# A change to a kernel

A Trainium2 kernel in Tile for eight cores. Each change is traced through the code before it is run; then its result is given, and at the end why.

## The inputs

From the reference program:

~~~python
kernel_name = 'mk_xattn_ffn_d1_seqx_r4_9a0e3e'
~~~

The reference program's inputs, by name, type and shape, before any split over the cores:

~~~text
x: bfloat16 [1, 2048, 256]
ctx_512: bfloat16 [1, 1601, 128]
L0_xattn_Wq: bfloat16 [256, 256]
L0_xattn_Wkv: bfloat16 [512, 128]
L0_xattn_Wo: bfloat16 [256, 256]
L0_ffn_kernel_router_DE: bfloat16 [256, 8]
L0_ffn_kernel_gating_EDF: bfloat16 [8, 256, 512]
L0_ffn_kernel_up_EDF: bfloat16 [8, 256, 512]
L0_ffn_kernel_down_EFD: bfloat16 [8, 512, 256]
~~~

## The kernel

This version passes the check below.

~~~python
import contextlib
import numpy as np
import concourse.bass as bass
from concourse import mybir
from concourse.masks import make_identity
from concourse.kernels.custom_comms.mesh import tile_mesh_allgather_device
F32 = mybir.dt.float32
BF = mybir.dt.bfloat16
ACT = mybir.ActivationFunctionType
ALU = mybir.AluOpType
T = 256
QB = 64
NB = T // QB
S = 1601
NJ = 12
E = 8
FF = 512
def input_shard_spec():
    return {"x": (None, ("core_a", "core_b", "hbm"), None)}
def _consts():
    c = np.zeros((128, 436), np.float32)
    p = np.arange(128)
    c[:, 0] = (p // 16) % 2 == 0
    c[:, 1] = (p // 16) % 2 == 1
    for h in range(8):
        c[:, 2 + h] = p // 16 == h
        c[:, 18 + 8 + h] = p // 16 == h
    for h in range(16):
        c[h, 34 + h % 2] = 1.0
        a = 164 + (h // 2) * 34 + (h % 2) * 17
        c[h, a:a + 17] = 1.0
    c[:, 36:164] = np.eye(128)
    return c
class _Buf:
    def __init__(self, pool):
        self.pool, self.users, self.left, self.t = pool, [], 0, None
class _Op:
    def __init__(self, eng, dur, fn, deps, p, acq, use, t):
        self.eng, self.dur, self.fn, self.p, self.acq, self.use, self.t = eng, dur, fn, p, acq, use, t
        self.deps = [d for d in deps if d is not None]
        self.outs, self.n, self.ready, self.end = [], len(self.deps), t, None
class _Sched:
    LAT = {("PE", "PE"): 0, ("DVE", "DVE"): 127, ("ACT", "ACT"): 30}
    def __init__(self, caps):
        self.caps, self.ops = dict(caps), []
    def op(self, eng, dur, fn, *deps, p=0.0, acq=None, use=(), t=0):
        o = _Op(eng, dur, fn, deps, p, acq, list(use), t)
        for d in o.deps:
            d.outs.append(o)
        for bf in o.use + ([acq] if acq else []):
            bf.users.append(o)
            bf.left += 1
        self.ops.append(o)
        return o
    def run(self):
        free = dict.fromkeys(("PE", "ACT", "DVE", "POOL"), 0)
        wait = {e: [o for o in self.ops if o.eng == e and o.n == 0] for e in free}
        now, running, order, todo = 0, [], [], len(self.ops)
        while todo or running:
            for e in free:
                if free[e] > now:
                    continue
                best = None
                for o in wait[e]:
                    if o.ready <= now and (o.acq is None or self.caps[o.acq.pool] > 0):
                        if best is None or o.p < best.p:
                            best = o
                if best is None:
                    continue
                wait[e].remove(best)
                if best.acq is not None:
                    self.caps[best.acq.pool] -= 1
                d = best.dur * (1.6 if e == "PE" and now < 7000 else 1)
                best.end = free[e] = now + d
                running.append(best)
                order.append(best)
                todo -= 1
            nxt = [o.end for o in running] + [o.ready for e in free for o in wait[e] if o.ready > now]
            assert nxt, "no operation can start"
            now = min(nxt)
            for o in [o for o in running if o.end <= now]:
                running.remove(o)
                for bf in o.use + ([o.acq] if o.acq else []):
                    bf.left -= 1
                    if bf.left == 0:
                        self.caps[bf.pool] += 1
                for c in o.outs:
                    c.n -= 1
                    c.ready = max(c.ready, o.end + self.LAT.get((o.eng, c.eng), 100))
                    if c.n == 0:
                        wait[c.eng].append(c)
        return order
def kernel(tc, ins, outs):
    nc = tc.nc
    x_d = ins["x"][0]
    z_d = ins["ctx_512"][0]
    wq_d, wkv_d, wo_d = ins["L0_xattn_Wq"], ins["L0_xattn_Wkv"], ins["L0_xattn_Wo"]
    wr_d = ins["L0_ffn_kernel_router_DE"]
    wg_d, wu_d, wd_d = (ins["L0_ffn_kernel_gating_EDF"], ins["L0_ffn_kernel_up_EDF"],
                        ins["L0_ffn_kernel_down_EFD"])
    out_d = outs[0][0]
    const_d = nc.inline_tensor(_consts(), name="kconsts")
    with contextlib.ExitStack() as st:
        cp = st.enter_context(tc.sbuf_pool(name="cp", bufs=1))
        wk = st.enter_context(tc.sbuf_pool(name="wk", bufs=2))
        ptp = st.enter_context(tc.sbuf_pool(name="ptp", bufs=12))
        ps_s = st.enter_context(tc.psum_pool(name="ps_s", bufs=2))
        ps_o = st.enter_context(tc.psum_pool(name="ps_o", bufs=1))
        ps_g = st.enter_context(tc.psum_pool(name="ps_g", bufs=2))
        ps_d = st.enter_context(tc.psum_pool(name="ps_d", bufs=1))
        ET = mybir.EngineType
        ordered = st.enter_context(contextlib.ExitStack())
        ordered.enter_context(tc.manual_schedule(engines={ET.PE, ET.Activation, ET.DVE}))
        sch = _Sched({"s": 2, "g": 2, "o": 1, "d": 1, "pt": 11})
        cur = [sch]
        def op(*a, **k):
            return cur[0].op(*a, **k)
        cst = cp.tile([128, 436], F32, name="cst")
        x_sb = cp.tile([128, 2, 256], BF, name="x_sb")
        z_sb = cp.tile([128, 13, 128], BF, name="z_sb")
        z64 = cp.tile([128, 128], BF, name="z64")
        wkv_sb = cp.tile([128, 4, 128], BF, name="wkv_sb")
        wq_sb = cp.tile([128, 2, 256], BF, name="wq_sb")
        wo_sb = cp.tile([128, 2, 256], BF, name="wo_sb")
        xr = x_d.rearrange("(t p) d -> p t d", p=128)
        wkvr = wkv_d.rearrange("(o p) l -> p o l", p=128)
        nc.sync.dma_start(out=x_sb[:, 0], in_=xr[:, 0])
        nc.scalar.dma_start(out=wkv_sb[:, 0], in_=wkvr[:, 0])
        nc.sync.dma_start(out=z_sb[:, 0:4, :], in_=z_d[0:512, :].rearrange("(p j) l -> p j l", p=128))
        nc.scalar.dma_start(out=wq_sb[:], in_=wq_d.rearrange("(o p) i -> p o i", p=128))
        nc.sync.dma_start(out=cst[:, 0:36], in_=const_d[:, 0:36])
        nc.sync.dma_start(out=z_sb[:, 4:12, :], in_=z_d[512:1536, :].rearrange("(p j) l -> p j l", p=128))
        nc.sync.dma_start(out=wkv_sb[:, 1:4], in_=wkvr[:, 1:4])
        nc.sync.dma_start(out=x_sb[:, 1], in_=xr[:, 1])
        nc.sync.dma_start(out=z64[0:64, :], in_=z_d[1536:1600, :])
        nc.sync.dma_start(out=z64[64:128, :], in_=z_d[1536:1600, :])
        nc.sync.dma_start(out=z_sb[0:1, 12, :], in_=z_d[1600:1601, :])
        nc.sync.dma_start(out=cst[:, 36:436], in_=const_d[:, 36:436])
        nc.sync.dma_start(out=wo_sb[:], in_=wo_d.rearrange("(o p) i -> p o i", p=128))
        x_res = cp.tile([64, NB, 256], BF, name="x_res")
        nc.sync.dma_start(out=x_res[:], in_=x_d.rearrange("(b p) d -> p b d", p=64))
        wr_b = cp.tile([128, 2, 8], BF, name="wr_b")
        nc.sync.dma_start(out=wr_b[:], in_=wr_d.rearrange("(k p) e -> p k e", p=128))
        wg = cp.tile([128, E, 2, FF], BF, name="wg")
        wu = cp.tile([128, E, 2, FF], BF, name="wu")
        wd = cp.tile([128, E, 4, 256], BF, name="wd")
        for e in range(E):
            nc.sync.dma_start(out=wg[:, e], in_=wg_d[e].rearrange("(k p) f -> p k f", p=128))
            nc.sync.dma_start(out=wu[:, e], in_=wu_d[e].rearrange("(k p) f -> p k f", p=128))
            nc.sync.dma_start(out=wd[:, e], in_=wd_d[e].rearrange("(f p) d -> p f d", p=128))
        vcopy = nc.vector.tensor_copy
        acopy = nc.scalar.copy
        def gbuf(shape, dt, name):
            return ps_g.tile(shape, dt, name=name, tag="g")
        def pe_evac(name, shape, dt, mm, evs, *deps, dur, p, t=0, pool="g", pe_p=None):
            bf = _Buf(pool)
            def go():
                bf.t = gbuf(shape, dt, name)
                mm(bf.t)
            m = op("PE", dur, go, *deps, p=p if pe_p is None else pe_p, acq=bf, t=t)
            return [op(e, d, (lambda f=f: f(bf.t)), m, p=pp, use=[bf]) for e, d, f, pp in evs]
        zz = cp.tile([128, 512], BF, name="zz")
        identb = cp.tile([128, 128], BF, name="identb")
        ident = cst[:, 36:164]
        nhalf = cp.tile([128, 2], F32, name="nhalf")
        onesb = cp.tile([128, 128], BF, name="onesb")
        tb = cp.tile([1, 1], F32, name="tb")
        V = cp.tile([128, NJ, 16, 17], BF, name="V")
        VL = cp.tile([128, 4, 2, 34], BF, name="VL")
        v1r = cp.tile([1, 16, 17], BF, name="v1r")
        Qp = [cp.tile([128, 2, T], BF, name=f"Qp{u}") for u in range(2)]
        Qz = [cp.tile([128, 4, 2, T], BF, name=f"Qz{u}") for u in range(2)]
        wr = cp.tile([128, 2, 8], F32, name="wr")
        o_zz = op("DVE", 280, lambda: nc.vector.memset(zz[:], 0.0), p=-9)
        op("ACT", 1400, lambda: nc.scalar.activation(tb[:], zz[0:1, 0:1], ACT.Exp), o_zz, p=-9, t=1400)
        o_id = op("POOL", 1700, lambda: make_identity(nc, identb[:]), p=-9)
        o_c = op("POOL", 170, lambda: (nc.gpsimd.memset(nhalf[:], -0.5), nc.gpsimd.memset(onesb[:], 1.0)), p=-8)
        o_qz0 = op("DVE", 1080, lambda: nc.vector.memset(Qz[0][:], 0.0), p=-8)
        def warm(n):
            dum = ps_d.tile([128, 512], F32, name="dum", tag="d")
            for _ in range(n):
                nc.tensor.matmul(dum[:], zz[:, 0:128], zz[:])
        op("PE", 1320, lambda: warm(5), o_zz, p=-9)
        xn = cp.tile([128, 2, 256], BF, name="xn")
        def ln1(t, arr, p):
            st1 = cp.tile([128, 6], F32, name=f"st1{t}")
            mv1 = cp.tile([128, 2], F32, name=f"mv1{t}")
            ve1 = cp.tile([128, 1], F32, name=f"ve1{t}")
            rs1 = cp.tile([128, 1], F32, name=f"rs1{t}")
            def f():
                nc.vector.bn_stats(st1[:], x_sb[:, t, :])
                nc.vector.bn_aggr(mv1[:], st1[:])
                nc.vector.tensor_scalar(ve1[:], mv1[:, 1:2], 1e-5, None, ALU.add)
            a = op("DVE", 740, f, p=p, t=arr)
            b = op("POOL", 505, lambda: nc.gpsimd.tensor_tensor(rs1[:], ve1[:], nhalf[:, 0:1], ALU.pow), a, o_c, p=-5)
            return op("DVE", 256, lambda: nc.vector.tensor_scalar(
                xn[:, t, :], x_sb[:, t, :], mv1[:, 0:1], rs1[:], ALU.subtract, ALU.mult), b, p=p)
        wkvT = cp.tile([128, 512], BF, name="wkvT")
        wqT = cp.tile([128, 2, 256], BF, name="wqT")
        zT = cp.tile([128, 13 * 128], BF, name="zT")
        zT1 = cp.tile([128, 1], BF, name="zT1")
        KT = [cp.tile([128, 13 * 128], BF, name=f"KT{u}") for u in range(2)]
        K1 = [cp.tile([128, 1], F32, name=f"K1{u}") for u in range(2)]
        xnT = cp.tile([128, 2, 256], BF, name="xnT")
        def tr4(src, n):
            def mm(ps):
                for i in range(n):
                    nc.tensor.transpose(ps[:, i * 128:(i + 1) * 128], src(i), identb[:])
            return mm
        def ztrans(c, eng, p, t):
            cp_ = acopy if eng == "ACT" else vcopy
            return pe_evac("pz", [128, 512], BF, tr4(lambda i: z_sb[:, 4 * c + i, :], 4),
                           [(eng, 478 if eng == "ACT" else 331, lambda ps: cp_(zT[:, c * 512:(c + 1) * 512], ps[:]), p)],
                           o_id, dur=264, p=p, t=t)[0]
        def kproj(u, c, eng, p, *deps):
            cp_ = acopy if eng == "ACT" else vcopy
            def mm(ps):
                nc.tensor.matmul(ps[:], wkvT[:, u * 128:(u + 1) * 128], zT[:, c * 512:(c + 1) * 512])
            return pe_evac("pk", [128, 512], F32, mm,
                           [(eng, 478 if eng == "ACT" else 598, lambda ps: cp_(KT[u][:, c * 512:(c + 1) * 512], ps[:]), p)],
                           *deps, dur=263, p=p)[0]
        def vproj(j0, p, *deps):
            def mm(ps):
                for i in range(2):
                    nc.tensor.matmul(ps[:, i, :], zT[:, (j0 + i) * 128:(j0 + i + 1) * 128], wkvT[:, 256:512])
            return pe_evac("pv", [128, 2, 256], F32, mm,
                           [("DVE", 598, lambda ps: vcopy(V[:, j0:j0 + 2, :, 0:16],
                                                          ps[:].rearrange("p i (h d) -> p i h d", d=16)), p)],
                           *deps, dur=263, p=p)[0]
        def xtrans(t, p, *deps):
            def mm(ps):
                for k in range(2):
                    nc.tensor.transpose(ps[:, k, :], xn[:, t, k * 128:(k + 1) * 128], identb[:])
            return pe_evac("px", [128, 2, 128], BF, mm,
                           [("DVE", 198, lambda ps: vcopy(xnT[:, :, t * 128:(t + 1) * 128], ps[:]), p)],
                           *deps, dur=132, p=p)[0]
        o_qz1 = op("POOL", 1735, lambda: nc.gpsimd.memset(Qz[1][:], 0.0), p=3)
        def qproj(u, t, p, *deps):
            ts = slice(t * 128, (t + 1) * 128)
            def mm(ps):
                for k in range(2):
                    nc.tensor.matmul(ps[:], wqT[:, k, u * 128:(u + 1) * 128], xnT[:, k, ts],
                                     start=(k == 0), stop=(k == 1))
            def ev(ps):
                for par in range(2):
                    nc.vector.tensor_scalar(Qp[u][:, par, ts], ps[:], cst[:, par:par + 1], None, ALU.mult)
            q = pe_evac("pqq", [128, 128], F32, mm, [("DVE", 516, ev, p)], *deps, dur=132, p=p)[0]
            def z():
                for g in range(4):
                    rs = slice(32 * g, 32 * g + 32)
                    nc.gpsimd.tensor_copy(Qz[u][rs, g, :, ts], Qp[u][rs, :, ts])
            return q, op("POOL", 1344, z, q, o_qz1 if u else o_qz0, p=t)
        J = -7.0
        o_xn0 = ln1(0, 2200, J)
        o_wk0 = pe_evac("pw", [128, 128], BF, tr4(lambda i: wkv_sb[:, 0, :], 1),
                        [("ACT", 158, lambda ps: acopy(wkvT[:, 0:128], ps[:]), J)], o_id, dur=66, p=J, t=2720)[0]
        o_z = [ztrans(0, "ACT", J, 3200)]
        o_xt0 = xtrans(0, J, o_xn0)
        def wq_mm(ps):
            for k in range(2):
                for o in range(2):
                    nc.tensor.transpose(ps[:, k, o * 128:(o + 1) * 128], wq_sb[:, o, k * 128:(k + 1) * 128], identb[:])
        o_wq = pe_evac("pq", [128, 2, 256], BF, wq_mm, [("DVE", 331, lambda ps: vcopy(wqT[:], ps[:]), J)],
                       o_id, dur=264, p=J, t=3650)[0]
        o_k = {(0, 0): kproj(0, 0, "ACT", J, o_wk0, o_z[0])}
        o_q = {(0, 0): qproj(0, 0, J, o_wq, o_xt0)}
        o_z.append(ztrans(1, "ACT", J + 1, 4700))
        jp = iter(range(1, 100))
        def nj():
            return 1 + next(jp) * 0.01
        o_k[0, 1] = kproj(0, 1, "DVE", J + 1, o_wk0, o_z[1])
        o_wkr = pe_evac("pwr", [128, 384], BF, tr4(lambda i: wkv_sb[:, i + 1, :], 3),
                        [("DVE", 265, lambda ps: vcopy(wkvT[:, 128:512], ps[:]), nj())], o_id, dur=198, p=nj(), t=5150)[0]
        o_z.append(ztrans(2, "DVE", nj(), 4700))
        o_k[0, 2] = kproj(0, 2, "DVE", nj(), o_wk0, o_z[2])
        o_q[1, 0] = qproj(1, 0, nj(), o_wq, o_xt0)
        o_k[1, 0] = kproj(1, 0, "DVE", nj(), o_wkr, o_z[0])
        o_v = {}
        o_v[0] = vproj(0, nj(), o_wkr, o_z[0])
        o_v[2] = vproj(2, nj(), o_wkr, o_z[0])
        o_k[1, 1] = kproj(1, 1, "DVE", nj(), o_wkr, o_z[1])
        o_v[4] = vproj(4, nj(), o_wkr, o_z[1])
        o_v[6] = vproj(6, nj(), o_wkr, o_z[1])
        o_k[1, 2] = kproj(1, 2, "DVE", nj(), o_wkr, o_z[2])
        o_v[8] = vproj(8, nj(), o_wkr, o_z[2])
        o_v[10] = vproj(10, nj(), o_wkr, o_z[2])
        o_vm = op("POOL", 848, lambda: nc.gpsimd.memset(V[:, :, :, 16:17], 1.0), p=1)
        def vlm():
            nc.gpsimd.memset(VL[:], 0.0)
            nc.gpsimd.memset(VL[0:64, :, 0, :].rearrange("p g (a c) -> p g a c", a=2)[:, :, :, 16:17], 1.0)
            nc.gpsimd.memset(VL[64:128, :, 1, :].rearrange("p g (a c) -> p g a c", a=2)[:, :, :, 16:17], 1.0)
            nc.gpsimd.memset(v1r[:], 1.0)
        o_vl = op("POOL", 600, vlm, p=2)
        o_wr = op("POOL", 136, lambda: nc.gpsimd.tensor_copy(wr[:], wr_b[:]), p=4, t=8200)
        woT = cp.tile([128, 2, 256], BF, name="woT")
        o_wo = []
        for o in range(2):
            wops = [cp.tile([128, 8, 16], BF, name=f"wop{o}{par}") for par in range(2)]
            def wcp(o=o, wops=wops):
                for par in range(2):
                    nc.gpsimd.tensor_copy(
                        wops[par][:], wo_sb[:, o, :].rearrange("p (r a d) -> p r a d", a=2, d=16)[:, :, par, :])
            c = op("POOL", 460, wcp, p=5, t=7700)
            def womm(ps, wops=wops):
                for par in range(2):
                    nc.tensor.transpose(ps[:, par, :], wops[par][:].rearrange("p r d -> p (r d)"), identb[:])
            o_wo.append(pe_evac("pw2", [128, 2, 128], BF, womm,
                                [("DVE", 198, lambda ps, o=o: vcopy(woT[:, :, o * 128:(o + 1) * 128], ps[:]), 3)],
                                c, o_id, dur=132, p=3)[0])
        V1 = cp.tile([16, 272], BF, name="V1")
        P1 = cp.tile([16, NB, 2, QB], BF, name="P1")
        kbs = [cp.tile([128, 16], BF, name=f"kb{u}") for u in range(2)]
        def lt_mm(ps):
            nc.tensor.transpose(ps[:, 0:128], z64[:], identb[:])
            nc.tensor.transpose(ps[:, 128:129], z_sb[0:1, 12, :], identb[0:1, 0:1])
        def lt_ev(ps):
            vcopy(zT[:, 1536:1664], ps[:, 0:128])
            vcopy(zT1[:], ps[:, 128:129])
        o_lt = pe_evac("pz3", [128, 256], BF, lt_mm, [("DVE", 200, lt_ev, nj())], o_id, dur=176, p=nj(), t=6300)[0]
        o_lk = []
        for u in range(2):
            def lk_mm(ps, u=u):
                nc.tensor.matmul(ps[:, 0:64], wkvT[:, u * 128:(u + 1) * 128], zT[:, 1536:1600])
                nc.tensor.matmul(ps[:, 64:65], wkvT[:, u * 128:(u + 1) * 128], zT1[:])
            def lk_ev(ps, u=u):
                vcopy(KT[u][:, 1536:1600], ps[:, 0:64])
                vcopy(K1[u][:], ps[:, 64:65])
                nc.vector.tensor_scalar(kbs[u][:], cst[:, 2 + 16 * u:18 + 16 * u], K1[u][:], None, ALU.mult)
            o_lk.append(pe_evac("pk3", [128, 65], F32, lk_mm, [("DVE", 470, lk_ev, nj())], o_lt, o_wkr, dur=70, p=nj())[0])
        def lv_mm(ps):
            nc.tensor.matmul(ps[:], zT[:, 1536:1664], wkvT[:, 256:512])
        def lv_ev(ps):
            for u in range(2):
                sl = slice(64 * u, 64 * u + 64)
                for a in range(2):
                    vcopy(VL[sl, :, u, 17 * a:17 * a + 16],
                          ps[sl, 128 * u:128 * u + 128].rearrange("p (g a d) -> p g a d", a=2, d=16)[:, :, a, :])
        o_lv = pe_evac("pv3", [128, 256], F32, lv_mm, [("DVE", 520, lv_ev, nj())], o_lt, o_wkr, o_vl, dur=131, p=nj())[0]
        o_v1r = pe_evac("pv1", [1, 256], F32, lambda ps: nc.tensor.matmul(ps[:], zT1[:], wkvT[:, 256:512]),
                        [("DVE", 390, lambda ps: vcopy(v1r[:, :, 0:16], ps[:].rearrange("p (h d) -> p h d", d=16)), nj())],
                        o_lt, o_wkr, o_vl, dur=180, p=nj())[0]
        o_v1 = pe_evac("pv1b", [16, 272], F32,
                       lambda ps: nc.tensor.matmul(ps[:], onesb[0:1, 0:16], v1r[:].rearrange("p h d -> p (h d)")),
                       [("DVE", 400, lambda ps: nc.vector.tensor_tensor(V1[:], ps[:], cst[0:16, 164:436], ALU.mult), 3)],
                       o_v1r, o_c, dur=200, p=3)[0]
        o_xt1 = xtrans(1, 3, ln1(1, 5600, 3))
        for u in range(2):
            o_q[u, 1] = qproj(u, 1, 3, o_wq, o_xt1)
        p1 = cp.tile([16, T], F32, name="p1")
        def k1_mm(ps):
            n = 0
            for u in range(2):
                for par in range(2):
                    nc.tensor.matmul(ps[:], kbs[u][:], Qp[u][:, par, :], start=(n == 0), stop=(n == 3))
                    n += 1
        o_p1e = pe_evac("ps1", [16, 256], F32, k1_mm,
                        [("ACT", 264, lambda ps: nc.scalar.activation(p1[:], ps[:], ACT.Exp, scale=0.25), 0)],
                        *o_lk, *[o_q[u, t][0] for u in range(2) for t in range(2)], dur=540, p=3)[0]
        def p1_ev():
            for par in range(2):
                nc.vector.tensor_scalar(P1[:, :, par, :], p1[:].rearrange("p (b q) -> p b q", b=NB),
                                        cst[0:16, 34 + par:35 + par], None, ALU.mult)
        o_p1 = op("DVE", 400, p1_ev, o_p1e, p=3)
        slots = [(b, s) for b in range(NB) for s in range(25)]
        banks = [(k, g) for k in range(25) for g in (0, 2, 1, 3)]
        tiles = [banks[i:i + 2] for i in range(0, 100, 2)]
        N_T = len(tiles)
        def scores(tl, mode, ps):
            for i in range(4):
                for bi, (k, g) in enumerate(tl):
                    b, s = slots[4 * k + i]
                    rows = {32: slice(32 * g, 32 * g + 32), 64: slice(64 * (g // 2), 64 * (g // 2) + 64),
                            128: slice(0, 128)}[mode]
                    r0 = rows.start
                    cols = slice(b * QB, (b + 1) * QB)
                    for u, keys, po in ([(s // 12, slice(s % 12 * 128, s % 12 * 128 + 128), 0)] if s < 24 else
                                        [(0, slice(1536, 1600), 0), (1, slice(1536, 1600), 64)]):
                        rhs = Qp[u][rows, :, cols] if mode == 32 else Qz[u][rows, g, :, cols]
                        nk = keys.stop - keys.start
                        nc.tensor.matmul(ps[po:po + nk, bi, i], KT[u][rows, keys], rhs, tile_position=(r0, po))
        o_exp, b_pt = [], []
        for ti, tl in enumerate(tiles):
            mode = 32 if ti < 4 else (128 if 13 <= ti < 22 else 64)
            bs, bp = _Buf("s"), _Buf("pt")
            deps, left = set(), 0
            for k, g in tl:
                for i in range(4):
                    b, s = slots[4 * k + i]
                    for u in ([s // 12] if s < 24 else [0, 1]):
                        q = o_q[u, b // 2]
                        deps |= {q[0] if mode == 32 else q[1], o_k[u, s % 12 // 4] if s < 24 else o_lk[u]}
                    left += s == 24
            def go(tl=tl, mode=mode, bs=bs):
                bs.t = ps_s.tile([128, 2, 4, 2, 64], F32, name="ps", tag="s")
                scores(tl, mode, bs.t)
            so = op("PE", (528 if mode == 128 else 373) + 55 * left, go, *deps, p=0 + ti * 0.001, acq=bs)
            def ex(bs=bs, bp=bp):
                bp.t = ptp.tile([128, 2, 4, 128], BF, name="ptile")
                nc.scalar.activation(bp.t[:].rearrange("p a b c -> p (a b c)"),
                                     bs.t[:].rearrange("p a b c d -> p (a b c d)"), ACT.Exp, scale=0.25)
            o_exp.append(op("ACT", 904, ex, so, p=2 + ti * 0.001, acq=bp, use=[bs]))
            b_pt.append(bp)
        o_bufs = [_Buf("o") for _ in range(NB)]
        o_av = {b: [] for b in range(NB)}
        for ti, tl in enumerate(tiles):
            per = {}
            for bi, (k, g) in enumerate(tl):
                for i in range(4):
                    b, s = slots[4 * k + i]
                    per.setdefault(b, []).append((s, g, bi, i))
            for b, items in per.items():
                deps = {o_exp[ti], o_vm}
                for s, g, bi, i in items:
                    deps.add(o_lv if s == 24 else o_v[s % 12 // 2 * 2])
                first = not o_av[b]
                def go(b=b, items=items, ti=ti, first=first):
                    if first:
                        o_bufs[b].t = ps_o.tile([128, 8, 34], F32, name="o_ps", tag="o")
                    o = o_bufs[b].t
                    for s, g, bi, i in items:
                        pslot = b_pt[ti].t[:, bi, i, :]
                        if s < 24:
                            u, j = divmod(s, 12)
                            pr = 4 * u + g
                            nc.tensor.matmul(o[:, pr, :], pslot,
                                             V[:, j, 2 * pr:2 * pr + 2, :].rearrange("p a c -> p (a c)"),
                                             start=first, stop=False, skip_group_check=True)
                            first = False
                        else:
                            nc.tensor.matmul(o[:].rearrange("p (u g) c -> p u g c", u=2)[:, :, g, :], pslot,
                                             VL[:, g, :, :], start=False, stop=False, skip_group_check=True)
                o_av[b].append(op("PE", 26 * len(items), go, *deps, *o_av[b][:1], p=20 + ti * 0.01,
                                  acq=o_bufs[b] if first else None,
                                  use=[b_pt[ti]] + ([] if first else [o_bufs[b]])))
        every = [cp.tile([64, 8, 258 if b == NB - 1 else 256], BF, name=f"every{b}") for b in range(NB)]
        rall = cp.tile([128, NB, 8], F32, name="rall")
        rcl = cp.tile([128, NB * 8], F32, name="rcl")
        rok = cp.tile([128, NB * 8], BF, name="rok")
        nok = cp.tile([64, 1], F32, name="nok")
        C = -3.0
        def chain(b, o_in=None):
            last = b == NB - 1
            t_ = {}
            def wt(name, shape, dt, bufs=2):
                if name not in t_:
                    t_[name] = wk.tile(shape, dt, name=name, bufs=bufs)
                return t_[name]
            def fin_o():
                nc.tensor.matmul(o_bufs[b].t[:].rearrange("p r c -> p (r c)"), P1[:, b].rearrange("p a q -> p (a q)"),
                                 V1[:], start=False, stop=True, skip_group_check=True)
            x = o_in or op("PE", 140, fin_o, *o_av[b], o_p1, o_v1, p=C, use=[o_bufs[b]])
            def norm():
                r, on, o = rall[:, b], wt("on", [128, 8, 16], F32), o_bufs[b].t
                for a in range(2):
                    sl = slice(64 * a, 64 * a + 64)
                    nc.vector.reciprocal(r[sl, :], o[sl, :, 17 * a + 16])
                for a in range(2):
                    sl = slice(64 * a, 64 * a + 64)
                    nc.vector.tensor_tensor(on[sl, :, :], o[sl, :, 17 * a:17 * a + 16],
                                            r[sl, :].unsqueeze(2).to_broadcast([64, 8, 16]), ALU.mult)
            x = op("DVE", 680, norm, x, p=C, use=[o_bufs[b]])
            fl = None
            if last and o_in is None:
                rf = rall[:].rearrange("p b r -> p (b r)")
                def safe():
                    nc.vector.tensor_scalar(rcl[:], rf, 1e-20, 1e20, ALU.max, ALU.min)
                    nc.vector.tensor_tensor(rok[:], rcl[:], rf, ALU.is_equal)
                fl = op("DVE", 330, safe, x, p=4)
                fl = pe_evac("pfl", [64, NB * 8], F32, lambda ps: nc.tensor.matmul(ps[:], onesb[:, 0:64], rok[:]),
                             [("DVE", 130, lambda ps: nc.vector.tensor_reduce(
                                 nok[:], ps[:], mybir.AxisListType.X, ALU.add), 1)], fl, dur=90, p=1)[0]
            def pt_mm(ps):
                nc.tensor.transpose(ps[:], t_["on"][:].rearrange("p r d -> p (r d)"), ident)
            def pt_ev(ps):
                oT = wt("oT", [128, 2, 128], BF)
                vcopy(oT[:, 0, :], ps[:])
                nc.vector.tensor_tensor(oT[:, 1, :], ps[:], oT[:, 0, :], ALU.subtract)
            x = pe_evac("pt", [128, 128], F32, pt_mm, [("DVE", 527, pt_ev, C)], x, dur=131, p=C)[0]
            def wo_mm(ps):
                n = 0
                for hl in range(2):
                    for a in range(2):
                        nc.tensor.matmul(ps[:], t_["oT"][:, hl, 64 * a:64 * a + 64], woT[:, a, :],
                                         start=(n == 0), stop=(n == 3))
                        n += 1
            def wo_ev(ps):
                x1 = wt("x1", [64, 256], F32, 4)
                st2, mv2, ve2 = wt("st2", [64, 6], F32), wt("mv2", [64, 2], F32), wt("ve2", [64, 1], F32)
                nc.vector.tensor_tensor(x1[:], ps[:], x_res[:, b, :], ALU.add)
                nc.vector.bn_stats(st2[:], x1[:])
                nc.vector.bn_aggr(mv2[:], st2[:])
                nc.vector.tensor_scalar(ve2[:], mv2[:, 1:2], 1e-5, None, ALU.add)
            x = pe_evac("pw3", [64, 256], F32, wo_mm, [("DVE", 1200, wo_ev, C)], x, *o_wo, dur=530, p=C)[0]
            x = op("POOL", 505, lambda: nc.gpsimd.tensor_tensor(
                wt("rs2", [64, 1], F32)[:], t_["ve2"][:], nhalf[0:64, 0:1], ALU.pow), x, o_c, p=C)
            x = op("DVE", 323, lambda: nc.vector.tensor_scalar(
                wt("xn2", [64, 256], F32)[:], t_["x1"][:], t_["mv2"][:, 0:1], t_["rs2"][:], ALU.subtract, ALU.mult), x, p=C)
            def px_mm(ps):
                for k in range(2):
                    nc.tensor.transpose(ps[:, k, :], t_["xn2"][:, k * 128:(k + 1) * 128], cst[0:64, 36:100])
            x, xb = pe_evac("px2", [128, 2, 64], F32, px_mm,
                            [("DVE", 198, lambda ps: vcopy(wt("xT", [128, 2, 64], F32)[:], ps[:]), C - 0.1),
                             ("DVE", 198, lambda ps: vcopy(wt("xTb", [128, 2, 64], BF, 4)[:], ps[:]), C)],
                            x, dur=132, p=C)
            def pr_mm(ps):
                for k in range(2):
                    nc.tensor.matmul(ps[:], t_["xT"][:, k, :], wr[:, k, :], start=(k == 0), stop=(k == 1))
            def r1(ps):
                nc.vector.max(wt("m8", [64, 8], F32)[:], ps[:])
                nc.vector.tensor_scalar(wt("nm", [64, 1], F32)[:], t_["m8"][:, 0:1], -0.5, None, ALU.mult)
                vcopy(wt("lg", [64, 8], F32)[:], ps[:])
            x = pe_evac("pr", [64, 8], F32, pr_mm, [("DVE", 345, r1, C)], x, o_wr, dur=250, p=C)[0]
            x = op("ACT", 130, lambda: nc.scalar.activation(
                wt("te", [64, 8], F32)[:], t_["lg"][:], ACT.Tanh, scale=0.5, bias=t_["nm"][:]), x, p=-1)
            def r2():
                td, pe, sm, p8 = (wt("td", [64, 8], F32), wt("pe", [64, 8], F32), wt("sm", [64, 1], F32),
                                  wt("p8", [64, 8], F32))
                nc.vector.tensor_scalar(td[:], t_["te"][:], -1.0, 1.0, ALU.mult, ALU.add)
                nc.vector.reciprocal(td[:], td[:])
                nc.vector.scalar_tensor_tensor(pe[:], t_["te"][:], 1.0, td[:], ALU.add, ALU.mult, accum_out=sm[:])
                nc.vector.max(p8[:], pe[:])
                nc.vector.reciprocal(sm[:], sm[:])
                nc.vector.scalar_tensor_tensor(wt("dp", [64, 1], F32)[:], p8[:, 0:1], p8[:, 1:2], sm[:],
                                               ALU.subtract, ALU.mult)
            x = op("DVE", 1180, r2, x, p=C)
            x = op("ACT", 94, lambda: nc.scalar.activation(
                wt("t2", [64, 2], F32)[:, 0:1], t_["dp"][:], ACT.Tanh, scale=0.5), x, p=-1)
            def r3():
                f = 1.0 if last else 0.5
                t2, wa, wb, w = t_["t2"], wt("wa", [64, 8], F32), wt("wb", [64, 8], F32), wt("w", [64, 8], BF)
                nc.vector.tensor_scalar(t2[:, 1:2], t2[:, 0:1], -0.5 * f, 0.5 * f, ALU.mult, ALU.add)
                nc.vector.tensor_scalar(wa[:], t_["lg"][:], t_["m8"][:, 0:1], t2[:, 0:1], ALU.is_ge, ALU.mult)
                nc.vector.tensor_scalar(wb[:], t_["lg"][:], t_["m8"][:, 1:2], t2[:, 1:2], ALU.is_ge, ALU.mult)
                nc.vector.scalar_tensor_tensor(w[:], wa[:], f, wb[:], ALU.mult, ALU.add)
            x = op("DVE", 850, r3, x, p=C)
            x = op("DVE" if last else "POOL", 602 if last else 995, lambda: (nc.vector if last else nc.gpsimd).tensor_tensor(
                wt("wdg", [64, 8, 64], BF)[:], identb[0:64, 0:64].unsqueeze(1).to_broadcast([64, 8, 64]),
                t_["w"][:].unsqueeze(2).to_broadcast([64, 8, 64]), ALU.mult), x, p=C)
            def xw_ev(k):
                def f(ps):
                    nc.vector.tensor_tensor(wt("xw", [128, 2, 8, 64], BF, 4)[:, k], ps[:],
                                            t_["xTb"][:, k, :].unsqueeze(1).to_broadcast([128, 8, 64]), ALU.mult)
                return f
            xws = pe_evac("pwb", [128, 8, 64], F32, lambda ps: nc.tensor.matmul(
                ps[:].rearrange("p e t -> p (e t)"), onesb[0:64, :], t_["wdg"][:].rearrange("p e t -> p (e t)")),
                [("DVE", 602, xw_ev(0), C), ("DVE", 602, xw_ev(1), C)], x, xb, dur=263, p=C)
            bd = _Buf("d")
            F = 30 + 5 * b
            prev, sh, o_down = [], {}, []
            for e in range(E):
                if last and e % 8 in (0, 1, 2, 3, 6, 7):
                    new = e % 2 == 0
                    bg = sh.setdefault(e // 2, _Buf("s"))
                else:
                    new, bg = True, _Buf("g")
                h = {}
                def pg(bg=bg, e=e):
                    return bg.t[:, e % 2].rearrange("p (a f) c q -> p a (f c) q", a=2) if bg.pool == "s" else bg.t
                def gate(e=e, bg=bg, new=new, pg=pg):
                    if new:
                        bg.t = (ps_s.tile([128, 2, 4, 2, 64], F32, name="pg3", tag="s") if bg.pool == "s" else
                                gbuf([128, 2, 4, 64], F32, "pg"))
                    for f in range(4):
                        for k in range(2):
                            nc.tensor.matmul(pg()[:, 0, f, :], wg[:, e, k, f * 128:(f + 1) * 128], t_["xTb"][:, k, :],
                                             start=(k == 0), stop=(k == 1))
                def up(e=e, pg=pg):
                    for f in range(4):
                        for k in range(2):
                            nc.tensor.matmul(pg()[:, 1, f, :], wu[:, e, k, f * 128:(f + 1) * 128],
                                             t_["xw"][:, k, e, :], start=(k == 0), stop=(k == 1))
                def act(h=h, pg=pg):
                    h["th"] = wk.tile([128, 4, 64], F32, name="th", bufs=6)
                    if last:
                        nc.scalar.activation(h["th"][:], pg()[:, 0], ACT.Silu)
                    else:
                        nc.scalar.activation(h["th"][:], pg()[:, 0], ACT.Tanh, scale=0.5)
                def prod(h=h, pg=pg):
                    a = h["th"]
                    if not last:
                        a = wk.tile([128, 4, 64], F32, name="a")
                        nc.vector.scalar_tensor_tensor(a[:], h["th"][:], 1.0, pg()[:, 0], ALU.add, ALU.mult)
                    h["h"] = wk.tile([128, 4, 64], BF, name="h", bufs=8)
                    nc.vector.tensor_tensor(h["h"][:], a[:], pg()[:, 1], ALU.mult)
                def down(e=e, h=h):
                    if e == 0:
                        bd.t = ps_d.tile([128, 2, 64], F32, name="pd", tag="d")
                    for dd in range(2):
                        for f in range(4):
                            nc.tensor.matmul(bd.t[:, dd, :], wd[:, e, f, dd * 128:(dd + 1) * 128], h["h"][:, f, :],
                                             start=(e == 0 and f == 0 and dd == 0), stop=(e == E - 1 and f == 3),
                                             skip_group_check=True)
                gdeps = [xb] + ([] if last else xws) + ([o_exp[-1]] if last else []) + ([] if new else [prev[-1]])
                og = op("PE", 264, gate, *gdeps, p=F + 2 + e * 0.01, acq=bg if new else None, use=[] if new else [bg])
                prev.append(og)
                ou = op("PE", 264, up, og, *xws, p=F + 1 + e * 0.01, use=[bg])
                oa = op("ACT", 264, act, og, ou if not last else None, p=1 if not last else 3, use=[bg])
                oh = op("DVE", 335 if last else 800, prod, oa, ou, p=5, use=[bg])
                o_down.append(op("PE", 264, down, oh, *o_down[:1], p=F + e * 0.01,
                                 acq=bd if e == 0 else None, use=[] if e == 0 else [bd]))
            x = op("DVE", 198, lambda: vcopy(wt("ds", [128, 2, 64], F32)[:], bd.t[:]), *o_down, p=C + 0.5, use=[bd])
            def pf_mm(ps):
                for dd in range(2):
                    nc.tensor.transpose(ps[:, dd * 128:(dd + 1) * 128], t_["ds"][:, dd, :], ident)
            def pf_ev(ps):
                n = 258 if last else 256
                Y = wt(f"Y{n}", [64, n], BF)
                if last:
                    nc.vector.tensor_scalar(Y[:, 256:258], nok[:].to_broadcast([64, 2]), -1.0, 128.0 * NB * 8,
                                            ALU.mult, ALU.add)
                nc.vector.tensor_tensor(Y[:, 0:256], ps[:], t_["x1"][:], ALU.add)
                tile_mesh_allgather_device(tc, every[b][:], Y[:], "R p f -> S p R f", replica_groups=[list(range(8))])
                nc.sync.dma_start(out=out_d.rearrange("(r b p) d -> b p r d", r=8, p=64)[b], in_=every[b][:, :, 0:256])
            pe_evac("pf", [64, 256], F32, pf_mm, [("DVE", 335, pf_ev, C + 0.5)], x, fl, dur=264, p=C + 0.5)
        for b in range(NB):
            chain(b)
        for o in sch.run():
            o.fn()
        ordered.close()
        bad = cp.tile([1, 1], F32, name="bad")
        badi = cp.tile([1, 1], mybir.dt.int32, name="badi")
        nc.vector.tensor_reduce(bad[:], every[NB - 1][0:1, :, 256], mybir.AxisListType.X, ALU.max)
        nc.vector.tensor_scalar(badi[:], bad[:], 1.0, None, ALU.min)
        flag = nc.values_load(badi[0:1, 0:1], min_val=0, max_val=1)
        VS = cp.tile([65, 16, 17], BF, name="VS")
        with tc.If(flag > 0):
            for u in range(2):
                vcopy(KT[u][:, 1600:1601], K1[u][:])
            vcopy(zT[:, 1600:1601], zT1[:])
            pv = gbuf([65, 256], F32, "pvs")
            nc.tensor.matmul(pv[:], zT[:, 1536:1601], wkvT[:, 256:512])
            vcopy(VS[:, :, 0:16], pv[:].rearrange("p (h d) -> p h d", d=16))
            nc.vector.memset(VS[:, :, 16:17], 1.0)
            for b in range(NB):
                cols = slice(b * QB, (b + 1) * QB)
                o = ps_o.tile([128, 8, 34], F32, name="o_ps", tag="o")
                for pr in range(8):
                    u, g = divmod(pr, 4)
                    qs = wk.tile([128, 128], BF, name="qs")
                    vcopy(qs[:].rearrange("p (a q) -> p a q", a=2), Qz[u][:, g, :, cols])
                    m2 = wk.tile([128, 2], F32, name="m2")
                    for c in range(2):
                        n = 1024 if c == 0 else 577
                        ps = ps_s.tile([128, 1024], F32, name="pm", tag="s")
                        for k0 in range(0, n, 512):
                            k1 = min(k0 + 512, n)
                            nc.tensor.matmul(ps[:, k0:k1], qs[:], KT[u][:, c * 1024 + k0:c * 1024 + k1])
                        nc.vector.reduce_max(m2[:, c:c + 1], ps[:, 0:n], mybir.AxisListType.X)
                    m = wk.tile([128, 1], F32, name="m")
                    mh = wk.tile([128, 1], BF, name="mh")
                    ml = wk.tile([128, 1], F32, name="ml")
                    mhf = wk.tile([128, 1], F32, name="mhf")
                    nc.vector.tensor_tensor(m[:], m2[:, 0:1], m2[:, 1:2], ALU.max)
                    vcopy(mh[:], m[:])
                    vcopy(mhf[:], mh[:])
                    nc.vector.tensor_tensor(ml[:], m[:], mhf[:], ALU.subtract)
                    dg = wk.tile([128, 2, 128], BF, name="dg")
                    nc.vector.tensor_scalar(dg[:, 0], ident, mhf[:], -1.0, ALU.mult, ALU.mult)
                    nc.vector.tensor_scalar(dg[:, 1], ident, ml[:], -1.0, ALU.mult, ALU.mult)
                    for js in (range(0, 8), range(8, 13)):
                        ps = ps_s.tile([128, 8, 128], F32, name="pse", tag="s")
                        pt = ptp.tile([128, 8, 128], BF, name="ptile")
                        for i, j in enumerate(js):
                            nk = 128 if j < NJ else 65
                            nc.tensor.matmul(ps[0:nk, i], KT[u][:, j * 128:j * 128 + nk], qs[:], start=True, stop=False)
                            for d in range(2):
                                nc.tensor.matmul(ps[0:nk, i], onesb[:, 0:nk], dg[:, d], start=False, stop=(d == 1))
                        nf = sum(j < NJ for j in js)
                        nc.scalar.activation(pt[:, 0:nf], ps[:, 0:nf], ACT.Exp, scale=0.25)
                        if nf < len(js):
                            nc.scalar.activation(pt[0:65, nf], ps[0:65, nf], ACT.Exp, scale=0.25)
                        for i, j in enumerate(js):
                            vs = V[:, j, 2 * pr:2 * pr + 2, :] if j < NJ else VS[:, 2 * pr:2 * pr + 2, :]
                            nc.tensor.matmul(o[:, pr, :], pt[0:128 if j < NJ else 65, i],
                                             vs.rearrange("p a c -> p (a c)"), start=(pr == 0 and j == 0),
                                             stop=(pr == 7 and j == NJ), skip_group_check=True)
                o_bufs[b].t = o
                cur[0] = _Sched({})
                chain(b, op("DVE", 0, lambda: None))
                for q in cur[0].ops:
                    q.fn()
~~~

## The check

Each version is built for the chip and then run in the instruction-level simulator with its race detector on. The run must end, and the outputs must be finite and agree with the reference within bounds. A version can fail by a data race, a semaphore race, a deadlock, NaN or inf, wrong values, a read of memory that it has not written, or a refusal by the build. The simulator fills memory that was never written with NaN and refuses most reads of bytes that still belong to an earlier tile. Tile gives a tile its slot at its first write; tiles of one tag take their slots in the order in which the code first writes them, while other ready work may be reordered; a deadlock over slots is found when the kernel is built.

## Change 1, to the kernel above

~~~diff
--- before.py
+++ after.py
@@ -53,7 +53,7 @@
         self.ops.append(o)
         return o
     def run(self):
-        free = dict.fromkeys(("PE", "ACT", "DVE", "POOL"), 0)
+        free = dict.fromkeys(("PE", "ACT", "DVE", "POOL", "GATHER"), 0)
         wait = {e: [o for o in self.ops if o.eng == e and o.n == 0] for e in free}
         now, running, order, todo = 0, [], [], len(self.ops)
         while todo or running:
@@ -432,7 +432,11 @@
                 o_av[b].append(op("PE", 26 * len(items), go, *deps, *o_av[b][:1], p=20 + ti * 0.01,
                                   acq=o_bufs[b] if first else None,
                                   use=[b_pt[ti]] + ([] if first else [o_bufs[b]])))
-        every = [cp.tile([64, 8, 258 if b == NB - 1 else 256], BF, name=f"every{b}") for b in range(NB)]
+        every = [cp.tile([64, 8, 256], BF, name=f"every{b}") for b in range(NB)]
+        unsafe = cp.tile([64, 2], BF, name="unsafe")
+        unsafes = cp.tile([64, 8, 2], BF, name="unsafes")
+        bad = cp.tile([1, 1], F32, name="bad")
+        badi = cp.tile([1, 1], mybir.dt.int32, name="badi")
         rall = cp.tile([128, NB, 8], F32, name="rall")
         rcl = cp.tile([128, NB * 8], F32, name="rcl")
         rok = cp.tile([128, NB * 8], BF, name="rok")
@@ -459,16 +463,25 @@
                     nc.vector.tensor_tensor(on[sl, :, :], o[sl, :, 17 * a:17 * a + 16],
                                             r[sl, :].unsqueeze(2).to_broadcast([64, 8, 16]), ALU.mult)
             x = op("DVE", 680, norm, x, p=C, use=[o_bufs[b]])
-            fl = None
             if last and o_in is None:
                 rf = rall[:].rearrange("p b r -> p (b r)")
                 def safe():
                     nc.vector.tensor_scalar(rcl[:], rf, 1e-20, 1e20, ALU.max, ALU.min)
                     nc.vector.tensor_tensor(rok[:], rcl[:], rf, ALU.is_equal)
+                def share(ps):
+                    nc.vector.tensor_reduce(nok[:], ps[:], mybir.AxisListType.X, ALU.add)
+                    nc.vector.tensor_scalar(unsafe[:], nok[:].to_broadcast([64, 2]), -1.0, 128.0 * NB * 8,
+                                            ALU.mult, ALU.add)
+                    tile_mesh_allgather_device(tc, unsafes[:], unsafe[:], "R p f -> S p R f",
+                                               replica_groups=[list(range(8))])
                 fl = op("DVE", 330, safe, x, p=4)
                 fl = pe_evac("pfl", [64, NB * 8], F32, lambda ps: nc.tensor.matmul(ps[:], onesb[:, 0:64], rok[:]),
-                             [("DVE", 130, lambda ps: nc.vector.tensor_reduce(
-                                 nok[:], ps[:], mybir.AxisListType.X, ALU.add), 1)], fl, dur=90, p=1)[0]
+                             [("DVE", 330, share, 1)], fl, dur=90, p=1)[0]
+                ga = op("GATHER", 6000, lambda: None, fl)
+                def count():
+                    nc.vector.tensor_reduce(bad[:], unsafes[0:1, :, 0], mybir.AxisListType.X, ALU.max)
+                    nc.vector.tensor_scalar(badi[:], bad[:], 1.0, None, ALU.min)
+                op("DVE", 350, count, ga, p=8)
             def pt_mm(ps):
                 nc.tensor.transpose(ps[:], t_["on"][:].rearrange("p r d -> p (r d)"), ident)
             def pt_ev(ps):
@@ -603,24 +616,16 @@
                 for dd in range(2):
                     nc.tensor.transpose(ps[:, dd * 128:(dd + 1) * 128], t_["ds"][:, dd, :], ident)
             def pf_ev(ps):
-                n = 258 if last else 256
-                Y = wt(f"Y{n}", [64, n], BF)
-                if last:
-                    nc.vector.tensor_scalar(Y[:, 256:258], nok[:].to_broadcast([64, 2]), -1.0, 128.0 * NB * 8,
-                                            ALU.mult, ALU.add)
-                nc.vector.tensor_tensor(Y[:, 0:256], ps[:], t_["x1"][:], ALU.add)
+                Y = wt("Y", [64, 256], BF)
+                nc.vector.tensor_tensor(Y[:], ps[:], t_["x1"][:], ALU.add)
                 tile_mesh_allgather_device(tc, every[b][:], Y[:], "R p f -> S p R f", replica_groups=[list(range(8))])
-                nc.sync.dma_start(out=out_d.rearrange("(r b p) d -> b p r d", r=8, p=64)[b], in_=every[b][:, :, 0:256])
-            pe_evac("pf", [64, 256], F32, pf_mm, [("DVE", 335, pf_ev, C + 0.5)], x, fl, dur=264, p=C + 0.5)
+                nc.sync.dma_start(out=out_d.rearrange("(r b p) d -> b p r d", r=8, p=64)[b], in_=every[b][:])
+            pe_evac("pf", [64, 256], F32, pf_mm, [("DVE", 335, pf_ev, C + 0.5)], x, dur=264, p=C + 0.5)
         for b in range(NB):
             chain(b)
         for o in sch.run():
             o.fn()
         ordered.close()
-        bad = cp.tile([1, 1], F32, name="bad")
-        badi = cp.tile([1, 1], mybir.dt.int32, name="badi")
-        nc.vector.tensor_reduce(bad[:], every[NB - 1][0:1, :, 256], mybir.AxisListType.X, ALU.max)
-        nc.vector.tensor_scalar(badi[:], bad[:], 1.0, None, ALU.min)
         flag = nc.values_load(badi[0:1, 0:1], min_val=0, max_val=1)
         VS = cp.tile([65, 16, 17], BF, name="VS")
         with tc.If(flag > 0):
~~~

### Trace

1. The hunks in order.
 - `free` in `_Sched.run` gains a key "GATHER". It is model only and names no chip engine.
 - `every[3]` shrinks from [64, 8, 258] to [64, 8, 256] BF. New tiles in `cp`: `unsafe` [64, 2] BF and `unsafes` [64, 8, 2] BF. `bad` and `badi` move up to this place.
 - In `chain`, `fl = None` goes. `share` now reduces PSUM tile "pfl" (tag "g") into `nok`, writes `unsafe`, and gathers it into `unsafes`. A "GATHER" op of 6000 follows, then `count` on DVE (p=8), which writes `bad` and `badi`.
 - In `pf_ev`, tags Y256 and Y258 become one tag "Y" [64, 256]. The out DMA reads all of `every[b]`, and the `fl` dependency goes.
 - After `ordered.close()`, the two vector instructions go; `values_load` stays.

2. Does the model scheduler accept the new key? `wait = {e: [...] for e in free}` makes a list for "GATHER". When `fl` ends, `wait[c.eng].append(c)` finds that list. `o.acq is None` holds for `ga`, so it starts at once; its end enters `nxt` through `running`. `LAT.get(..., 100)` covers the unknown pair. `ga` has one dependency, `fl`, and `count` has one, `ga`, so `todo` reaches zero. `o.fn()` for `ga` is an empty lambda. In the fallback, `cur[0].ops` runs in list order and the block is guarded by `o_in is None`, so no GATHER op is made there. No KeyError and no assertion arises.

3. Names. `fl` is now set only inside the `if`, and every use (`..., fl, dur=90`, then `ga = op(..., fl)`) is inside it too. The last `pe_evac("pf", ..., x, dur=264, ...)` no longer names it. `bad` and `badi` exist before `chain(b)` is called, and `values_load(badi...)` comes later in the same function. The names hold.

4. Who writes what `count` reads? `unsafes[0:1, :, 0]` is element 0 of each of the eight rank rows, at byte offsets 0, 4, ..., 28 of partition 0. The gather pattern "R p f -> S p R f" with R=8, p=64, f=2 gives [64, 8, 2], so all eight rows are written. The source `unsafe` is written in full by `tensor_scalar(unsafe[:], nok[:].to_broadcast([64, 2]), ...)`. In program order the gather call sits in `share`, the op `fl`; `count` follows through `ga`. The 6000 is only an estimate in the model; on the chip the wait comes from the tracked dependency on `unsafes`, the same tracking that makes the out DMA wait for `every[b]`. A late gather delays `count`; it does not let it read early.

5. Values. With b = 0..3 all in range, `rok` is 1 over 128 partitions and 32 columns. The ones matmul gives 128 in each column, and the reduce gives 4096. Then 4096 × -1 + 128·4·8 = 0, so `bad` = 0, `badi` = 0, and the branch is not taken. One unsafe entry gives 1, and `min` with 1.0 gives 1. Rounding a nonzero count to BF cannot make it zero. All cores take the maximum over the same eight rows, so all take the same branch. `rall` is complete when `safe` runs only if the norms of b=0..2 have been placed earlier: all four chains share one accumulator slot (`"o": 1`), and `norm` is a user of `o_bufs[b]`, so block 3 cannot acquire it before those norms. That is closed.

6. Operands. `share` has VectorE reading one PSUM tensor, ps [64, 32] fp32, and writing SBUF; the second instruction reads only SBUF. `count` reduces a [1, 8] view and writes a 4-byte int32 element, the shapes of the removed lines. GpSimd gets no PSUM operand. The "pfl" buffer is released after `share`, whose last PSUM read is its first instruction.

7. A question about the small gather: each rank lands 4 bytes per partition, beside its neighbours' 4 bytes in one 32-byte row. The Trainium skill's DMA page says that transfers below 512 B make the SDMA engine do a read-modify-write. Could neighbouring ranks lose bytes? The same page reports lost writes for accumulating DMAs on the same bytes; it gives no such loss for plain copies to disjoint bytes. The eight destinations are disjoint: 4R to 4R+4. This costs speed, and the printed lines show no overlapping access. The gather's own DMAs and semaphores are left out.

8. A question of deadlock: `count` sits in the fixed DVE order and holds DVE until eight cores have sent. Each sender needs `share`, which lies before `count` on that core's DVE, and all cores have the same order. `share` needs `safe`, the PE matmul and the "g" slot, all placed earlier. DVE work after `count` is not needed by any core's `unsafe` send: that send reads only `unsafe`. With p=8 `count` is also picked only when no DVE op of lower p is ready. The cycle does not close.

9. Tag "Y" has `bufs=2` and now serves b=0, 1, 2, 3. The third and fourth Y to be written each wait for the release of an earlier one's slot; for b=3 this wait is new. A release follows the gather that reads the tile, which was issued earlier on every core. `every[b]` is a separate tile for each b, so no receive waits for a later Y. Four more come in the fallback, each after the earlier gathers. No cycle here.

10. The removed block held back the flag until the last large gather had arrived. What went with it? Now `values_load` may finish while `every[3]` is still in flight. With flag 0 nothing else touches `every` or `out_d`; the out DMA of b=3 reads `every[3]` and waits for its gather. With flag 1 the fallback rewrites `every[b]` and `out_d`, and these are tracked tiles and the same DRAM tensor, so the earlier out DMA is ordered first locally. For peers, the handshake inside the gather is not printed; the previous version already gathered into the same `every[b]` a second time there.

11. Removing `fl` from "pf": nothing in `pf_ev` reads `nok` any more, so no wait is lost. `Y[:]` is fully written by one `tensor_tensor`, and `every[b][:]` at 256 columns is fully gathered. In the fallback, chain 3 also uses the 256-wide Y, matching `every[3]`.

12. Space: `every[3]` loses 8·2·2 = 32 B per partition, Y258's two slots (about 1 KiB or more) go, and `unsafe` and `unsafes` add 36 B before padding. The total does not grow meaningfully.

13. Could the changed model times (330 for 130, and one extra DVE op) upset slots outside `caps`, namely `th` (6), `h` (8) and `a` (2), besides the tags that `wt` allocates? Dependencies and the main priorities are unchanged, and `count` allocates none of these. The shift is small, though the full order cannot be printed by hand.

14. Weighing: no fault was followed to a failure. The riskiest new access is the DVE read of `unsafes` in the middle of the fixed order; it is closed by `ga = op("GATHER", 6000, lambda: None, fl)`, which puts it after the gather call in program order, together with the tracked dependency on the tile. Residual doubt lies in the unprinted gather at 4 bytes per partition and in the shifted order. The forecast is a pass.

Verdict before the run: it passes the check (chance of passing: 83 in 100).

### Result

The version deadlocked.

~~~text
concourse.bass_interp.DeadlockException: Deadlock detected!
Tile h_2607 (needed by I-2608, InstTensorTensor from kernel.py::597) is waiting for a slot of tag 'h' (without tag= or offset=, a tile's tag is its name) of pool 'wk' (bufs=8); all of that tag's slots are held by h_2350, h_2381, h_2453, h_2484, h_2517, h_2540, h_2563, h_2586.
If the tiles on a line above must be live at the same time, raise bufs= for their tag or give some of them another tag.
Core 0, ins I-2619, InstMatmult from kernel.py::603 deadlocked waiting for instruction I-2608, InstTensorTensor from kernel.py::597 to complete in instruction I-2619
Core 0, ins I-2620, InstMatmult from kernel.py::603 deadlocked waiting for instruction I-2608, InstTensorTensor from kernel.py::597 to complete in instruction I-2620
Core 0, ins I-2620, InstMatmult from kernel.py::603 deadlocked waiting for instruction I-2619, InstMatmult from kernel.py::603 to start in instruction I-2620
Core 0, ins I-2621, InstMatmult from kernel.py::603 deadlocked waiting for instruction I-2620, InstMatmult from kernel.py::603 to start in instruction I-2621
Core 0, ins I-2624, InstMatmult from kernel.py::603 deadlocked waiting for instruction I
~~~

## Trying a fix

`h_2607`, the tile that `prod` writes in I-2608, finds all eight slots of tag `h` held. The matmuls I-2619 to I-2621 of `down` wait on I-2608 or on the matmul before. PE order is fixed, so the held tiles' own `down` calls likely stand behind I-2619; the message is cut. `_Sched` has no cap for `h`. Block 3 can take "s" slots for six experts while block 2 needs "g", yet its `down` waits for the single "d" slot. If block 3 takes that slot first, block 2's eight tiles can therefore pile up beside one that block 3 still needs, since its experts 4 and 5 use "g" after block 2's gates. The longer `share` and the added `count` shifted the order. A repair can cover every order: four blocks of eight experts make 32 tiles. A model cap could stop with block 2 holding all eight.

~~~diff
--- before.py
+++ after.py
@@ -594,5 +594,5 @@
                         a = wk.tile([128, 4, 64], F32, name="a")
                         nc.vector.scalar_tensor_tensor(a[:], h["th"][:], 1.0, pg()[:, 0], ALU.add, ALU.mult)
-                    h["h"] = wk.tile([128, 4, 64], BF, name="h", bufs=8)
+                    h["h"] = wk.tile([128, 4, 64], BF, name="h", bufs=32)
                     nc.vector.tensor_tensor(h["h"][:], a[:], pg()[:, 1], ALU.mult)
                 def down(e=e, h=h):
~~~

With 32 slots none of the 32 tiles of the ordered part waits for a release. Tag `th` stays within its six: two "g" buffers hold one each and two "s" buffers two each. The 24 added slots take 12,288 B per partition; the printed tiles then sum to roughly 192,000 B of about 212,992 B. Unprinted gather space and the new small gather, which the deadlock may have hidden, remain as risks, but a pass is likelier. Chance of passing: 82 in 100.

The patched version passed the check.

The run confirms that 32 slots of `h` end the deadlock and that this order passes; the patched version was not run on a chip. It cures the fault and gives up 12,288 B per partition, with no overlap and no part of the change lost. That block 2's tiles were the holders, and that their `down` calls stood behind I-2619, is inferred, since the lines that would show it are left out. No run tested `share` or `count` alone, so which of them shifted the order is not shown.

## Why change 1 failed

The rule: where `manual_schedule` fixes the order of PE, ACT and DVE, no first write of a tile may wait for a slot whose release itself waits, through that order, for the same write. In straight code, as many slots as the order keeps live are enough; fewer hold only where the orders let each release come first. The order comes from `sch.run()`, whose caps are `{"s": 2, "g": 2, "o": 1, "d": 1, "pt": 11}`; none counts `h`. Before the change nothing but the particular order protected `bufs=8`.

On a chip. The build stops while the instructions are being ordered, so no program exists and nothing reaches a chip.

The trace in hindsight. Step 13 reached the right place and closed it wrongly. It named "slots outside `caps`, namely `th` (6), `h` (8) and `a` (2)", then dismissed them with "Dependencies and the main priorities are unchanged, and `count` allocates none of these."

Whether `count` allocates `h` does not matter; the order of `prod` against `down` does, and durations feed it. The dependencies were also not unchanged: `fl` left "pf", and `ga` and `count` were added. The printed loop in `run` is deterministic, so replaying it would have given the peak of `h` tiles between `prod` and the last matmul of `down`; where that peak exceeds eight, the PE order tells whether a release stands behind the waiting write. The other two tags were safe for a reason that the step did not give: `th` lives only while its "g" or "s" buffer is held, and `a` is written and read within one `prod`.

Step 8 tested only the cycle through the gathers, which says nothing about a cycle through the slots of `h`. The weighing in step 14 then kept "the shifted order" as mere residual doubt. The count in step 5 holds, and so does the verdict of step 12 on space; the patched version fits even with 24 more slots of `h`.

To carry over. When a change alters durations, priorities, dependencies or operations in a hand-made schedule that fixes engine order, recount the live tiles of every tag which that schedule's capacities omit, here `h`, because the old `bufs` may have fitted only the old order.
